# A change to a kernel

A Trainium2 kernel in raw Bass. Each change is traced through the code before it is run; then its result is given, and at the end why.

## The inputs

From the reference program:

~~~python
kernel_name = 'mk_lm_tower_d2_tok_ids512_r4_35aa5e'
~~~

The reference program's inputs, by name, type and shape:

~~~text
x: int32 [2, 1024]
L0_tok_emb_table: float32 [16, 89]
L0_tok_proj_w: float32 [528, 39]
L0_tok_proj_b: float32 [39]
L0_attn_W_in: float32 [128, 1536]
L0_attn_b_in: float32 [1536]
L0_attn_W_out: float32 [512, 128]
L0_attn_b_out: float32 [128]
L0_ffn_pin_w: float32 [256, 128]
L0_ffn_pin_b: float32 [128]
L0_ffn_router_w: float32 [128, 8]
L0_ffn_router_b: float32 [8]
L0_ffn_w1: float32 [8, 128, 512]
L0_ffn_b1: float32 [8, 512]
L0_ffn_w2: float32 [8, 512, 128]
L0_ffn_b2: float32 [8, 128]
L0_ffn_pout_w: float32 [128, 256]
L0_ffn_pout_b: float32 [256]
L0_ffn_ln_g: float32 [128]
L0_ffn_ln_b: float32 [128]
L1_ffn_expert_weights: float32 [1024, 2]
L1_ffn_expert_indices: int32 [1024, 2]
L1_ffn_w1: float32 [8, 128, 512]
L1_ffn_w2: float32 [8, 512, 128]
~~~

## The kernel

This version passes the check below. Parts that the changes do not touch are left out, as marked.

~~~python
from contextlib import ExitStack
import numpy as np
import concourse.bass as bass
from concourse import mybir
P = 128
B, L, D = 2, 1024, 128
VOCAB, D_EMB, D_STFT = 16, 89, 39
N_FFT, N_FREQ, N_FRAMES = 64, 33, 17
NFR = B * N_FRAMES
H, DK = 8, 64
LN_EPS = 1e-5
TB = L // P
NT = B * TB
HALF = 512
VOCAB_AT = 64
SEL_K = VOCAB_AT + VOCAB
VW = 96
# ... lines 18 to 20 left out
E, FF = 8, 512
FC = FF // P
RES = 8
M64 = L // 2 // RES
NYQ = B * RES * M64
NF = NYQ + B
FT = 9
C8 = float(np.sqrt(0.5))
POOL_CONSTS = 12
FAST = 256
DIVIDE_AT = 6
FOURIER_LOADS = 15
TILES = (FT, TB)
# ... lines 34 to 39 stand in the diff
F32R = mybir.dt.float32r
BF16 = mybir.dt.bfloat16
I32 = mybir.dt.int32
# ... lines 43 to 46 left out
def max_chunks():
    return [(j, c, min(HALF, P * (j + 1) - HALF * c)) for j in range(TB) for c in range(2)
            if P * (j + 1) > HALF * c]
def score_chunks():
    out = []
    for half in range(2):
        for i in range(TB):
            first = max(P * i, HALF * half)
            if first < HALF * (half + 1):
                out.append((half, i, first, HALF * (half + 1) - first))
    return out
def tower(nc, a, out):
# ... lines 59 to 63 left out
    with ExitStack() as ctx:
        def sb(name, shape, dt=F32):
            return ctx.enter_context(nc.sbuf_tensor(name, shape, dt))
        def sem(name):
            return ctx.enter_context(nc.semaphore(name))
        bank = [ctx.enter_context(nc.psum_tensor(f"bank{i}", [P, HALF], F32)) for i in range(8)]
# ... lines 70 to 74 left out
        ident = sb("ident", [P, P])
# ... lines 76 to 94 left out
        arena_r = sb("arena_r", [P, 8 * L], F32R)
# ... lines 96 to 99 left out
        query_hh = [arena_r[:, L * i:L * (i + 1)] for i in range(0, 2)]
        query_lm = [arena_r[:, L * i:L * (i + 1)] for i in range(2, 4)]
        key_hl = [arena_r[:, L * i:L * (i + 1)] for i in range(4, 6)]
        key_h1 = [arena_r[:, L * i:L * (i + 1)] for i in range(6, 8)]
        o_t = [part(16384 + 512 * i, HALF) for i in range(2)]
        tok_sel = part(8192, B * L)
        tok_tab = part(10240, D)
        seen = part(10368, VOCAB, NFR, rows=slice(0, N_FFT))
        re_sq = part(10912, VOCAB * NFR, rows=slice(0, N_FREQ))
        im_sq = part(11456, VOCAB * NFR, rows=slice(0, N_FREQ))
        mag = part(12000, VOCAB, NFR, rows=slice(0, N_FREQ))
        proj_w = part(12544, VOCAB, D_STFT, rows=slice(0, N_FREQ))
        proj_b = part(13184, D_STFT, rows=slice(0, NFR))
        dft64 = part(13248, 2, N_FREQ, rows=slice(0, N_FFT))
# ... lines 114 to 121 stand in the diff
        vocab_col = sb("vocab_col", [P, 1])
        w_head = sb("w_head", [P, P])
        w_head_hi = sb("w_head_hi", [P, P], F32R)
        w_head_lo = sb("w_head_lo", [P, P], F32R)
        b_head = sb("b_head", [P, 1])
        k_high_up = sb("k_high_up", [P, L], F32R)
        max_cols = sb("max_cols", [P, MAX_END])
        w_out = sb("w_out", [P, 4, D])
        b_out = sb("b_out", [P, D])
        mask_b = sb("mask_b", [P, P], BF16)
        ident_b = sb("ident_b", [P, P], BF16)
# ... lines 133 to 141 left out
        xf = part(5632, 2, NF)
        h_hi = arena_r[:, 0:FT * P]
        h_lo = arena_r[:, FT * P:2 * FT * P]
        hid_f = [part(8840 + 4104 * i, FC, NF) for i in range(2)]
        acc_f = part(17048, FT, D)
        moe_t = part(18200, FT * P)
        wsel_t = part(19352, FT * P, rows=slice(0, E))
# ... lines 149 to 152 left out
        p_2 = [part(8192 * i, TB, L) for i in range(2)]
        z_one = part(16384, NT, 130)
        hid_g = [part(4096 * i, FC, L) for i in range(2)]
        acc_g = part(18464, TB, D)
        fwd_single = sb("fwd_single", [P, 258])
        fwd_pair = sb("fwd_pair", [P, 6, 256])
        inverse = sb("inverse", [P, 14, P])
# ... lines 160 to 165 stand in the diff
        pin_b = sb("pin_b", [P, 1])
        router_w = sb("router_w", [P, E])
        router_b = sb("router_b", [P, E])
        b2 = sb("b2", [E, D])
# ... lines 170 to 173 left out
        expert_no = sb("expert_no", [P, E])
        logits = sb("logits", [P, FT, E])
        top8 = sb("top8", [P, FT, 8])
        idx8 = sb("idx8", [P, FT, 8], U32)
# ... lines 178 to 183 stand in the diff
        wsel_f = sb("wsel_f", [P, FT, E])
        gate_w = sb("gate_w", [P, TB, 2])
        gate_i = sb("gate_i", [P, TB, 2], I32)
        gate_no = sb("gate_no", [P, TB, 2])
        wsel_g = sb("wsel_g", [P, TB, E])
# ... lines 189 to 192 left out
        attn_loaded = sem("attn_loaded")
        w_head_loaded = sem("w_head_loaded")
        pool_const = sem("pool_const")
# ... lines 196 to 206 left out
        h_ready = sem("h_ready")
# ... lines 208 to 214 left out
        ln_lo_ready = sem("ln_lo_ready")
        consts_b = sem("consts_b")
        v_done = sem("v_done")
        v_ready = sem("v_ready")
# ... lines 219 to 223 left out
        k_low = sem("k_low")
        gate_passed = sem("gate_passed")
        q_moved = sem("q_moved")
        k_moved = sem("k_moved")
        k_moved_h1 = sem("k_moved_h1")
        w_v_split = sem("w_v_split")
# ... lines 230 to 240 left out
        b_v_out_done = sem("b_v_out_done")
        b_out_ready = sem("b_out_ready")
# ... lines 243 to 248 left out
        pad_cleared = sem("pad_cleared")
# ... lines 250 to 261 left out
        logits_ready = sem("logits_ready")
        top_ready = sem("top_ready")
        idx_ready = sem("idx_ready")
        gap_ready = sem("gap_ready")
        odds_ready = sem("odds_ready")
        route = sem("route")
# ... lines 268 to 274 stand in the diff
        of_ready = sem("of_ready")
        inv_done = sem("inv_done")
        comb_ready_a = sem("comb_ready_a")
# ... lines 278 to 291 left out
        acc_ready = [sem("acc_ready0"), sem("acc_ready1")]
        z_ready = sem("z_ready")
        scores2_done = sem("scores2_done")
        probs2_ready = sem("probs2_ready")
        pv2_done = sem("pv2_done")
        den2_ready = sem("den2_ready")
# ... lines 298 to 304 stand in the diff
        def spectrum(copy, eng, b, ready):
            grouped = xf[:, :, 0:NYQ].rearrange("p c (g m) -> p c g m", m=M64)
            eng.wait_ge(spec_done, 4 * b + 1)
            copy(grouped[:, :, b * RES, :], bank[4 * b][:, 0:2 * M64].rearrange("p (c m) -> p c m", c=2)).then_inc(ready, 1)
            copy(grouped[:, :, b * RES + 4, :], bank[4 * b][:, 256:256 + 2 * M64].rearrange("p (c m) -> p c m", c=2)).then_inc(ready, 1)
            copy(xf[:, :, NYQ + b:NYQ + b + 1], bank[4 * b][:, 2 * M64:2 * M64 + 2].unsqueeze(2)).then_inc(ready, 1)
            for r in range(1, 4):
                eng.wait_ge(spec_done, 4 * b + r + 1)
                pair = grouped[:, :, b * RES + r:b * RES + 9 - r:8 - 2 * r, :]
                copy(pair, bank[4 * b + r][:, 0:4 * M64].rearrange("p (k c m) -> p c k m", k=2, c=2)).then_inc(ready, 1)
        block = ctx.enter_context(nc.Block())
        @block.sync
        def _(sp):
# ... lines 318 to 327 left out
            sp.dma_start(ident[:], a["ident"]).then_inc(attn_loaded, 16)
            sp.dma_start(mask_f, a["mask"]).then_inc(attn_loaded, 16)
            sp.dma_start(w_v, a["w_v"]).then_inc(attn_loaded, 16)
            sp.dma_start(b_v, a["b_v"]).then_inc(attn_loaded, 16)
            sp.dma_start(w_out[:], a["w_out"].rearrange("(c p) d -> p c d", p=P)).then_inc(attn_loaded, 16)
            sp.dma_start(b_out[:], a["b_out"]).then_inc(attn_loaded, 16)
# ... lines 334 to 342 left out
            with sp.Fori(0, H - 1) as hd:
# ... lines 344 to 346 left out
                sp.wait_ge(k_low, hd * 4 + 4)
# ... lines 348 to 383 left out
        def _(pool):
# ... lines 385 to 421 left out
            pool.wait_ge(attn_loaded, 6 * 16)
            pool.tensor_copy(w_v_hi, w_v).then_inc(w_v_split, 1)
            pool.wait_ge(w_v_split, 1)
            pool.tensor_tensor(w_v_lo, w_v, w_v_hi, ALU.subtract).then_inc(w_v_split, 1)
# ... lines 426 to 433 left out
            def passed(sig, count, n, i, first=False):
# ... lines 435 to 437 left out
                pool.tensor_tensor(gate[:], zero[:], zero[:], ALU.add).then_inc(gate_passed, 1)
# ... lines 439 to 447 left out
            pool.wait_ge(v_ready, NT)
            copy_values(0, 0)
            pool.wait_ge(ln_ready, NT)
            pool.tensor_tensor(base[:], h[:], ln[:], ALU.add).then_inc(base_ready, 1)
            pool.wait_ge(base_ready, 1)
            pool.wait_ge(b_out_ready, 1)
            pool.tensor_tensor(base[:], base[:], b_out[:].unsqueeze(1).broadcast_to([P, NT, D]), ALU.add).then_inc(base_ready, 1)
# ... lines 455 to 462 left out
            def split_w1(n, i):
                pool.wait_ge(w1_loaded[i], (n - i) * 8 + 16)
                pool.tensor_tensor(w1_hi[i][:], w1[i][:], zero[:].broadcast_to([P, FF]), ALU.add).then_inc(w1_split, 1)
                pool.wait_ge(w1_split, n * 2 + 1)
                pool.tensor_tensor(w1_lo[i][:], w1[i][:], w1_hi[i][:], ALU.subtract).then_inc(w1_split, 1)
# ... lines 468 to 470 left out
            inverse_roots(3, 1)
            fill(h_hi[:, NF:FT * P], slice(0, P), zero, FT * P - NF).then_inc(pad_cleared, 1)
            pool.wait_ge(pad_cleared, 1)
# ... lines 474 to 479 stand in the diff
            pool.wait_ge(base_f_ready, 1)
            pool.tensor_tensor(base[:], base[:], ln_b[:].unsqueeze(1).broadcast_to([P, NT, D]), ALU.add).then_inc(base_f_ready, 1)
            with pool.Fori(0, E - 3, 2) as e:
# ... lines 483 to 485 left out
            for i in range(2):
                pool.wait_ge(hidden_done[0], (E - 1 + i) * GROUPS[0])
                split_w1(E + i, i)
# ... lines 489 to 499 left out
            with pool.Fori(0, E - 3, 2) as e:
                for i in range(2):
                    pool.wait_ge(hidden_done[1], (e + i) * GROUPS[1] + GROUPS[1])
                    split_w1(e + i + (E + 2), i)
        @block.scalar
        def _(act):
# ... lines 506 to 512 left out
            for i in range(4):
                act.wait_ge(tok_done, i + 1)
                act.copy(h[:, 4 * i:4 * i + 4, :], bank[i].rearrange("p (t d) -> p t d", d=D)).then_inc(h_ready, 1)
            def features_down(n, b):
                for i in range(2):
                    act.wait_ge(turned, 2 * n + i + 1)
                    first = b * L + HALF * i
                    act.copy(ln_hi[:, first:first + HALF], turn_bank(n, i)[:]).then_inc(ln_hi_ready, 1)
# ... lines 521 to 530 stand in the diff
                act.wait_ge(qk_done, n * 2 + c + 1)
                act.activation(query_hh[b][0:DK, cols], pj[c][0:DK, :], ACT.Identity, bias=b_head[0:DK, :]).then_inc(q_high, 1)
                if not first and c == 0:
                    act.wait_ge(k_moved, n * 16)
                    act.wait_ge(k_moved_h1, n * 16)
                act.activation(k_high_up[DK:P, cols], pj[c][DK:P, :], ACT.Identity, bias=b_head[DK:P, :]).then_inc(k_high, 1)
            def exp_head(hd, b, last=False):
                n = hd * B + b
                for c, (half, i, first, width) in enumerate(s_chunks):
                    if c == 0 or s_chunks[c - 1][0] != half:
                        act.wait_ge(pv_done[half], n + 1)
                    act.wait_ge(scores_done, n * NS + c + 1)
                    before = max(FAST - width, 0)
                    act.activation(p_t[:, s_first[c]:s_first[c] + width], st[c % 2][:, before:before + width], ACT.Exp, scale=DK ** -0.5).then_inc(probs_ready, 1)
# ... lines 545 to 558 stand in the diff
            exp_head(H - 1, 0, last=True)
            exp_head(H - 1, 1, last=True)
            for t in range(NT):
# ... lines 562 to 564 left out
                act.copy(o_t[t % 2], bank[t % 2][:]).then_inc(o_t_ready, 1)
            act.wait_ge(fourier_loaded, FOURIER_LOADS * 16)
            spectrum(act.copy, act, 0, spec_ready_a)
# ... lines 568 to 582 left out
            def hidden_rest(layer):
                hidden(layer, 1, 1)
                with act.Fori(0, E - 3, 2) as e:
                    for i in range(2):
                        act.wait_ge(expert_done[layer], (e + i) * TILES[layer] + TILES[layer])
                        hidden(layer, e + i + 2, i)
# ... lines 589 to 606 stand in the diff
            act.wait_ge(pad_cleared, 3)
            for b in range(B):
                features_down(2 + b, b)
                for c in range(2 * TB):
                    act.wait_ge(scores2_done, b * 2 * TB + c + 1)
                    act.activation(p_2[b][:, c % TB, HALF * (c // TB):HALF * (c // TB + 1)], bank[c % 2][:], ACT.Exp, bias=minus_shift[:]).then_inc(probs2_ready, 1)
            features_down(4, 0)
            hidden(1, 0, 0)
            hidden_rest(1)
        @block.vector
        def _(dve):
# ... lines 618 to 622 left out
            dve.scalar_tensor_tensor(out=re_sq, in0=re_sq, scalar=1e-33, in1=im_sq, op0=ALU.max, op1=ALU.add).then_inc(power_ready, 1)
            dve.wait_ge(tok_loaded, 4 * 16)
            dve.wait_ge(enc_done, 1)
            dve.tensor_tensor(tok_tab[0:NFR, D_EMB:D], bank[4][0:NFR, 0:D_STFT], proj_b, ALU.add).then_inc(tab_ready, 1)
            def statistics(n, b, rows=h):
                for t in range(b * TB, (b + 1) * TB):
                    dve.bn_stats(stats[:, t, :], rows[:, t, :]).then_inc(stats_done, 1)
# ... lines 630 to 634 left out
                dve.tensor_scalar(var_eps[:, tiles], mv[:, tiles, 1], LN_EPS, None, ALU.add).then_inc(var_ready, 1)
            def normalise(n, b):
                dve.wait_ge(rstd_ready, n + 1)
                for t in range(b * TB, (b + 1) * TB):
                    dve.tensor_scalar(ln[:, t, :], h[:, t, :], mv[:, t, 0:1], rstd[:, t:t + 1], ALU.subtract, ALU.mult).then_inc(ln_ready, 1)
            dve.wait_ge(h_ready, 2)
            def low_features(n, b):
                for i in range(2):
                    dve.wait_ge(ln_hi_ready, 2 * n + i + 1)
                    first = b * L + HALF * i
# ... lines 645 to 661 stand in the diff
                    cols = slice(HALF * c, HALF * (c + 1))
                    dve.wait_ge(q_high, n * 2 + c + 1)
                    dve.wait_ge(k_high, n * 2 + c + 1)
                    dve.scalar_tensor_tensor(out=query_lm[b][0:DK, cols], in0=pj[c][0:DK, :], scalar=b_head[0:DK, :], in1=query_hh[b][0:DK, cols], op0=ALU.add, op1=ALU.subtract).then_inc(q_low, 1)
                    dve.scalar_tensor_tensor(out=key_hl[b][DK:P, cols], in0=pj[c][DK:P, :], scalar=b_head[DK:P, :], in1=k_high_up[DK:P, cols], op0=ALU.add, op1=ALU.subtract).then_inc(k_low, 1)
# ... lines 667 to 682 left out
            def max_rows(hd, b):
                dve.wait_ge(max_turned, hd * B + b + 1)
                to = query_lm[b][MAX_AT:MAX_END, :].rearrange("p (t q) -> p t q", q=P)
                diagonal = ident[MAX_AT:MAX_END, MAX_AT:MAX_END].unsqueeze(2).broadcast_to([TB, TB, P])
# ... lines 687 to 696 left out
            def vector_head(hd, b, last=False):
                n_next = not (last and b == 1)
# ... lines 699 to 701 left out
                if n_next:
                    maxima(hd + b, 1 - b, DIVIDE_AT, NM)
                    max_rows(hd + b, 1 - b)
# ... lines 705 to 717 stand in the diff
            vector_head(H - 1, 0, last=True)
            vector_head(H - 1, 1, last=True)
            dve.wait_ge(base_ready, 2)
            def fold(b):
                dve.wait_ge(ln_ready, 2 * NT - TB + b * TB)
                x = ln[:, b * TB:(b + 1) * TB]
                dve.tensor_tensor(sum4[:, b], x[:, 0:4], x[:, 4:8], ALU.add).then_inc(fold1, 1)
                dve.tensor_tensor(dif4[:, b], x[:, 0:4], x[:, 4:8], ALU.subtract).then_inc(fold1, 1)
                dve.wait_ge(fold1, 2 * b + 2)
                dve.tensor_tensor(ev2[:, b], sum4[:, b, 0:2], sum4[:, b, 2:4], ALU.add).then_inc(fold2, 1)
                dve.tensor_tensor(od2[:, b], sum4[:, b, 0:2], sum4[:, b, 2:4], ALU.subtract).then_inc(fold2, 1)
                dve.tensor_tensor(dd[:, b], dif4[:, b, 1], dif4[:, b, 3], ALU.subtract).then_inc(fold2, 1)
                dve.tensor_tensor(gg[:, b], dif4[:, b, 1], dif4[:, b, 3], ALU.add).then_inc(fold2, 1)
                dve.wait_ge(fold2, 4 * b + 4)
                dve.tensor_tensor(y[:, 0, b], ev2[:, b, 0], ev2[:, b, 1], ALU.add).then_inc(y_ready, 1)
                dve.tensor_tensor(y[:, 1, b], ev2[:, b, 0], ev2[:, b, 1], ALU.subtract).then_inc(y_ready, 1)
                for i, (pair, sign, rest) in enumerate(((dd, C8, 0), (dd, -C8, 0), (gg, C8, 2), (gg, -C8, 2))):
                    dve.scalar_tensor_tensor(out=y[:, 2 + i, b], in0=pair[:, b], scalar=sign, in1=dif4[:, b, rest], op0=ALU.mult, op1=ALU.add).then_inc(y_ready, 1)
            def low_in(i):
# ... lines 737 to 739 left out
                dve.scalar_tensor_tensor(out=h_lo[:, cols], in0=bank[PIN_BANK[i]][:, 0:n], scalar=pin_b[:], in1=h_hi[:, cols], op0=ALU.add, op1=ALU.subtract).then_inc(h_lo_ready, 1)
            for b in range(B):
                for i in range(2 * b, 2 * b + 2):
                    dve.wait_ge(out_done, 4 * i + 4)
                    dve.tensor_tensor(h[:, 4 * i:4 * i + 4, :], bank[4 + i].rearrange("p (t d) -> p t d", d=D), base[:, 4 * i:4 * i + 4, :], ALU.add).then_inc(h_ready, 1)
                dve.wait_ge(h_ready, 6 + 2 * b)
                statistics(2 + b, b)
                normalise(2 + b, b)
                if b == 1:
                    low_in(0)
                fold(b)
# ... lines 751 to 756 stand in the diff
            dve.wait_ge(logits_ready, 1)
            for t in range(FT):
                dve.max(top8[:, t, :], logits[:, t, :]).then_inc(top_ready, 1)
            dve.wait_ge(top_ready, FT)
            dve.tensor_tensor(gap[:], top8[:, :, 1:2], top8[:, :, 0:1], ALU.subtract).then_inc(gap_ready, 1)
            for t in range(FT):
                dve.max_index(idx8[:, t, :], top8[:, t, :], logits[:, t, :]).then_inc(idx_ready, 1)
            dve.wait_ge(idx_ready, FT)
            dve.tensor_copy(choice[:], idx8[:, :, 0:2]).then_inc(route, 1)
            dve.wait_ge(odds_ready, 1)
            dve.tensor_scalar(odds1[:], odds[:], 1.0, None, ALU.add).then_inc(route, 1)
# ... lines 768 to 770 left out
            dve.tensor_tensor(share[:, :, 1:2], odds[:], share[:, :, 0:1], ALU.mult).then_inc(route, 1)
            dve.wait_ge(route, 4)
            def weights_of(chosen, shares, nt, to, sig, first, ready):
                numbers = expert_no[:].unsqueeze(1).broadcast_to([P, nt, E])
                for k in range(2):
                    dve.tensor_tensor(pick[k][:, 0:nt], numbers, chosen[:, :, k:k + 1].broadcast_to([P, nt, E]), ALU.is_equal).then_inc(sig, 1)
                for k in range(2):
                    dve.wait_ge(sig, first + k + 1)
                    dve.tensor_tensor(pick[k][:, 0:nt], pick[k][:, 0:nt], shares[:, :, k:k + 1].broadcast_to([P, nt, E]), ALU.mult).then_inc(sig, 1)
# ... lines 780 to 788 stand in the diff
                    dve.wait_ge(acc_ready[layer], e * nt + t + 1)
                    dve.wait_ge(expert_done[layer], e * nt + t + 1)
                    dve.scalar_tensor_tensor(out=acc[0:rows, t, :], in0=bank[2 + t % RING[layer]][0:rows, 0:D], scalar=wsel[0:rows, t, bass.ds(e, 1)], in1=acc[0:rows, t, :], op0=ALU.mult, op1=ALU.add).then_inc(acc_ready[layer], 1)
            dve.wait_ge(wsel_ready, 1)
            with dve.Fori(0, E) as e:
                accumulate(0, e, FT, acc_f, wsel_f)
            dve.tensor_copy(gate_no[:], gate_i[:]).then_inc(gates, 1)
            dve.wait_ge(gates, 1)
            weights_of(gate_no[:], gate_w[:], TB, wsel_g, gates, 1, wsel_ready)
            for b in range(B):
                got = [bank[2 * b + k].rearrange("p (r d) -> p r d", d=D) for k in range(2)]
                dve.wait_ge(of_done, 2 * b + 1)
                dve.tensor_tensor(of[:, b, 0], got[0][:, 0, :], pout_b[:, 0, :], ALU.add).then_inc(of_ready, 1)
                dve.tensor_tensor(of[:, b, 1:4], got[0][:, 1:4], pout_b[:, 1:2, :].broadcast_to([P, 3, D]), ALU.add).then_inc(of_ready, 1)
                dve.wait_ge(of_done, 2 * b + 2)
                dve.tensor_tensor(of[:, b, 4:8], got[1], pout_b[:, 1:2, :].broadcast_to([P, 4, D]), ALU.add).then_inc(of_ready, 1)
# ... lines 805 to 809 left out
            def unfold(b):
# ... lines 811 to 819 left out
                for j, (even, odd, scale) in enumerate(((e0, d0, 1.0), (e1, d1, C8), (e2, d2, 1.0), (e3, d3, -C8))):
                    dve.scalar_tensor_tensor(out=ot[:, b * TB + j], in0=odd, scalar=scale, in1=even, op0=ALU.mult, op1=ALU.add).then_inc(ot_ready, 1)
                    dve.scalar_tensor_tensor(out=ot[:, b * TB + j + 4], in0=odd, scalar=-scale, in1=even, op0=ALU.mult, op1=ALU.add).then_inc(ot_ready, 1)
                dve.wait_ge(ot_ready, 8 * b + 8)
            def add_back(n, b):
# ... lines 825 to 829 left out
                for t in tiles:
                    dve.wait_ge(ot_scaled, t + 1)
                    dve.scalar_tensor_tensor(out=h[:, t, :], in0=ot[:, t, :], scalar=rstd[:, t:t + 1], in1=base[:, t, :], op0=ALU.mult, op1=ALU.add).then_inc(h2_ready, 1)
# ... lines 833 to 842 left out
            def attended(t):
# ... lines 844 to 846 left out
                dve.scalar_tensor_tensor(out=h[:, t, :], in0=bank[2 + t % 4][:, 0:D], scalar=den2[:, t:t + 1], in1=h[:, t, :], op0=ALU.mult, op1=ALU.add).then_inc(h3_ready, 1)
# ... lines 848 to 859 left out
            for t in range(TB):
                dve.tensor_copy(acc_g[:, t, :], h[:, t, :]).then_inc(acc_ready[1], 1)
            dve.wait_ge(wsel_ready, 2)
# ... lines 863 to 865 left out
        def _(pe):
# ... lines 867 to 872 left out
            for v in range(VOCAB):
                mm = pe.matmul(bank[4][0:NFR, 0:D_STFT], mag[:, v, :], proj_w[:, v, :], start=(v == 0), stop=(v == VOCAB - 1))
            mm.then_inc(enc_done, 1)
            pe.wait_ge(tab_ready, 1)
            pe.wait_ge(sel_ready, 1)
            for t in range(NT):
                mm = pe.matmul(bank[t // 4][:, D * (t % 4):D * (t % 4 + 1)], tok_sel[:, P * t:P * (t + 1)], tok_tab, start=True, stop=True)
                if t % 4 == 3:
                    mm.then_inc(tok_done, 1)
# ... lines 882 to 885 left out
            def turn_rows(n, b, batch):
                for i in range(2):
                    if n >= 1:
                        pe.wait_ge(ln_lo_ready, 2 * n + i - 1)
                    for k in range(4):
                        t = b * TB + 4 * i + k
                        pe.wait_ge(ln_ready, TB * batch + 4 * i + k + 1)
                        mm = pe.transpose(turn_bank(n, i)[:, P * k:P * (k + 1)], ln[:, t, :], ident[:])
                    mm.then_inc(turned, 1)
            pe.wait_ge(attn_loaded, 6 * 16)
            for k in range(4):
                mm = pe.matmul(bank[7][:, 0:D], b_v[:, k, :], w_out[:, k, :], start=(k == 0), stop=(k == 3))
            mm.then_inc(b_v_out_done, 1)
            def project_v(t):
# ... lines 900 to 914 stand in the diff
                    pe.wait_ge(k_low, n * 2 + c - 1)
                    pe.wait_ge(q_low, n * 2 + c - 1)
                x = slice(b * L + HALF * c, b * L + HALF * (c + 1))
                product3(pj[c][:], (w_head_hi[:], w_head_lo[:]), (ln_hi[:, x], ln_lo[:, x])).then_inc(qk_done, 1)
            def score_rows(hd, b, m, first=False):
                n = hd * B + b
                j, c, width = m_chunks[m]
                if m == 0:
                    pe.wait_ge(k_low, n * 2 + 2)
                    pe.wait_ge(q_moved, n * 16 + 16)
                    pe.wait_ge(k_moved, n * 16 + 16)
                if m == 0 and not first:
                    pe.wait_ge(max_row_ready, n)
                elif m >= 2 or not first:
                    pe.wait_ge(rows_used, n * NM + m - 1)
                to = sm[m % 2]
                on_diag = P * j < HALF * c + width and P * j >= HALF * c
                cols = max(width, FAST)
                mm = pe.matmul(to[:, 0:cols], query_hh[b][:, P * j:P * (j + 1)], key_hl[b][:, HALF * c:HALF * c + cols], start=True, stop=not on_diag)
                if on_diag:
                    mm = pe.matmul(to[:, width - P:width], ident_b[:], mask_b[:], start=False, stop=True)
                mm.then_inc(rows_done, 1)
            def turn_maxima(hd, b):
                pe.wait_ge(max_ready, hd * B + b + 1)
                pe.transpose(sm[0][0:MAX_END, 0:P], max_cols[:], ident[:]).then_inc(max_turned, 1)
            def scores(hd, b, c):
# ... lines 941 to 951 left out
                mm = pe.matmul(to, key_hl[b][:, keys], query_hh[b][:, queries], start=False, stop=not on_diag)
                if on_diag:
                    mm = pe.matmul(st[c % 2][:, before:before + P], mask_b[:], ident_b[:], start=False, stop=True)
                mm.then_inc(scores_done, 1)
            def weigh(hd, b, j):
# ... lines 957 to 964 left out
                for i in range(j + 1):
                    c = chunk_of[half, i]
                    at = s_first[c] + P * j - s_chunks[c][2]
                    mm = pe.matmul(pv[half][:, VW * (j % 4):VW * (j % 4 + 1)], p_t[:, at:at + P], v_head[b][:, i, :], start=(i == 0), stop=(i == j))
                if j % 4 == 3:
                    mm.then_inc(pv_done[half], 1)
            def tensor_head(hd, b, last=False):
                final = last and b == 1
                def rows(m):
# ... lines 974 to 979 left out
                for j in range(3):
                    weigh(hd, b, j)
                    scores(hd, b, j + 2)
                    rows(j + 2)
                scores(hd, b, 5)
                weigh(hd, b, 3)
                rows(5)
                for c in range(6, NS):
                    scores(hd, b, c)
                    rows(c)
                if not last:
                    if b == 0:
                        pe.wait_ge(w_head_split, hd * 2 + 4)
                    project(hd + 1, b, 0)
                weigh(hd, b, 4)
                if not final:
                    turn_maxima(hd + b, 1 - b)
                if not last:
# ... lines 998 to 1016 stand in the diff
            with pe.Fori(0, H - 1) as hd:
                tensor_head(hd, 0)
                tensor_head(hd, 1)
            tensor_head(H - 1, 0, last=True)
            tensor_head(H - 1, 1, last=True)
            def turn_heads(t):
# ... lines 1023 to 1025 left out
                for k in range(4):
                    mm = pe.transpose(bank[t % 2][:, P * k:P * (k + 1)], o_all[:, t, P * k:P * (k + 1)], ident[:])
                mm.then_inc(o_turned, 1)
            turn_heads(0)
            for t in range(NT):
# ... lines 1031 to 1033 left out
                for k in range(4):
                    mm = pe.matmul(bank[4 + t // 4][:, D * (t % 4):D * (t % 4 + 1)], o_t[t % 2][:, P * k:P * (k + 1)], w_out[:, k, :], start=(k == 0), stop=(k == 3))
                mm.then_inc(out_done, 1)
            pe.wait_ge(fourier_loaded, FOURIER_LOADS * 16)
            def transform(b):
                pe.wait_ge(h_ready, 6 + 2 * b)
# ... lines 1040 to 1052 left out
            def up(layer, e, i, g, first=False):
                c, k = g % FC, g // FC
                x_hi, x_lo = ((h_hi, h_lo), (ln_hi, ln_lo))[layer]
                if g == 0:
                    pe.wait_ge(w1_split, (e + layer * E) * 2 + 2)
# ... lines 1058 to 1063 left out
                product3(bank[g % 2][:, 0:n], (w1_hi[i][:, w], w1_lo[i][:, w]), (x_hi[:, x], x_lo[:, x])).then_inc(hidden_done[layer], 1)
            def down(layer, e, i, t):
                if t == 0:
                    pe.wait_ge(hidden_ready[layer], e * GROUPS[layer] + GROUPS[layer])
                    pe.wait_ge(w2_loaded[i], (e - i + layer * E) * 8 + 16)
                pe.wait_ge(acc_ready[layer], (e + 1) * TILES[layer] + t + 1 - RING[layer])
                hid = (hid_f if layer == 0 else hid_g)[i]
                rows = 2 if layer == 0 and t == FT - 1 else P
                for c in range(FC):
                    mm = pe.matmul(bank[2 + t % RING[layer]][0:rows, 0:D], hid[:, c, P * t:P * t + rows], w2[i][:, c, :], start=(c == 0), stop=(c == FC - 1))
                mm.then_inc(expert_done[layer], 1)
# ... lines 1075 to 1077 left out
            def experts(layer):
                def step(e, i, last=False):
                    for g in range(max(GROUPS[layer], TILES[layer])):
                        if g < GROUPS[layer] and not last:
# ... lines 1082 to 1087 stand in the diff
                step(E - 2, 0)
                step(E - 1, 1, last=True)
            def route(tiles):
                for t in tiles:
                    rows = slice(P * t, P * (t + 1))
                    pe.matmul(bank[4][:, ROUTER_AT + E * t:ROUTER_AT + E * (t + 1)], h_lo[:, rows].bitcast(F32), router_w[:], start=True, stop=False)
                    mm = pe.matmul(bank[4][:, ROUTER_AT + E * t:ROUTER_AT + E * (t + 1)], h_hi[:, rows].bitcast(F32), router_w[:], start=False, stop=True)
                mm.then_inc(router_done, 1)
# ... lines 1096 to 1102 left out
            project_in(1)
            project_in(2)
            pe.wait_ge(h_lo_ready, 3)
# ... lines 1106 to 1128 stand in the diff
                for r in range(RES):
                    to, at = bank[2 * b + r // 4], D * (r % 4)
                    rows = moe_t[:, (b * RES + r) * M64:(b * RES + r + 1) * M64]
                    pe.matmul(to[0:M64, at:at + D], rows, pout_w[:, 0, :], start=True, stop=True)
                    mm = pe.matmul(to[M64:P, at:at + D], rows, pout_w[:, 1, :], start=True, stop=True)
                    if r == 0:
                        mm = pe.matmul(to[M64:M64 + 1, at:at + D], moe_t[:, NYQ + b:NYQ + b + 1], pout_w[:, 0, :], start=True, stop=True)
                    if r % 4 == 3:
                        mm.then_inc(of_done, 1)
            plan = [[(0, 0)], [(1, 4)]] + [[(2 + 4 * (r - 1) + 2 * k + s, (r, 8 - r)[s]) for s in range(2)] for r in range(1, 4) for k in range(2)]
            for b in range(B):
                pe.wait_ge(of_ready, 3 * b + 3)
                for o, terms in enumerate(plan):
                    for n, (table, r) in enumerate(terms):
                        mm = pe.matmul(bank[4 + 2 * b + o // 4][:, D * (o % 4):D * (o % 4 + 1)], inverse[:, table, :], of[:, b, r], start=(n == 0), stop=(n == len(terms) - 1))
                    if o % 4 == 3:
                        mm.then_inc(inv_done, 1)
# ... lines 1146 to 1154 left out
            def weigh2(b, j):
# ... lines 1156 to 1160 left out
                for i in range(TB):
                    mm = pe.matmul(bank[2 + t % 4][:, 0:D + 1], p_2[b][:, i, P * j:P * (j + 1)], z_one[:, b * TB + i, 0:D + 1], start=(i == 0), stop=(i == TB - 1))
                mm.then_inc(pv2_done, 1)
            pe.wait_ge(ln_lo_ready, 6)
            for c in range(TB):
                scores2(0, c)
            for n in range(2 * B):
                if n == 1:
# ... lines 1169 to 1171 left out
                    pe.wait_ge(ln_lo_ready, 8)
# ... lines 1173 to 1233 left out
def layouts(x):
# ... lines 1235 to 1243 left out
    rows = lambda v: np.tile(np.asarray(v).reshape(1, -1), (P, 1))
# ... lines 1245 to 1277 left out
~~~

## The check

Each version is built for the chip and then run in the instruction-level simulator with its race detector on. The run must end, and the outputs must be finite and agree with the reference within bounds. A version can fail by a data race, a semaphore race, a deadlock, NaN or inf, wrong values, a read of memory that it has not written, or a refusal by the build. The simulator fills memory that was never written with NaN and refuses most reads of bytes that still belong to an earlier tile.

## Change 1, to the kernel above

~~~diff
--- before.py
+++ after.py
@@ -34,6 +34,8 @@
 PARTS = (((0, HALF), (HALF, HALF // 2), (HALF * 3 // 2, NF - HALF * 3 // 2)), ((0, HALF), (HALF, HALF)))
 GROUPS = (FC * 3, FC * 2)
 PIN_BANK = (2, 3, 2)
+WSEL_BANK = (6, 7, 5)
+MOE_BANK = (0, 1, 5)
 ROUTER_AT = 384
 RING = (3, 4)
 F32 = mybir.dt.float32
@@ -114,8 +116,6 @@
         w_v = part(16384, H * DK)
         b_v = part(16896, 4, P)
         mask_f = part(17408, P)
-        w_v_hi = arena_r[:, L:L + HALF]
-        w_v_lo = arena_r[:, L + HALF:2 * L]
         ids_i = part(14016, B * L, rows=slice(VOCAB_AT, SEL_K)).bitcast(I32)
         frames_i = part(16064, NFR, rows=slice(0, N_FFT)).bitcast(I32)
         vocab_row = sb("vocab_row", [N_FFT, VOCAB])
@@ -160,6 +160,7 @@
         w1 = [sb(f"w1_{i}", [P, FF]) for i in range(2)]
         w1_hi = [sb(f"w1_hi_{i}", [P, FF], F32R) for i in range(2)]
         w1_lo = [sb(f"w1_lo_{i}", [P, FF], F32R) for i in range(2)]
+        w_v_hi, w_v_lo = w1_hi[0][:], w1_lo[0][:]
         w2 = [sb(f"w2_{i}", [P, FC, D]) for i in range(2)]
         b1 = [sb(f"b1_{i}", [P, FC]) for i in range(2)]
         pin_w = sb("pin_w", [P, 2, D])
@@ -178,6 +179,7 @@
         choice = sb("choice", [P, FT, 2])
         gap = sb("gap", [P, FT, 1])
         odds = sb("odds", [P, FT, 1])
+        euler = sb("euler", [P, FT, 1])
         odds1 = sb("odds1", [P, FT, 1])
         share = sb("share", [P, FT, 2])
         pick = [sb(f"pick{i}", [P, FT, E]) for i in range(2)]
@@ -268,7 +270,6 @@
         wsel_ready = sem("wsel_ready")
         wsel_turned = sem("wsel_turned")
         wsel_t_ready = sem("wsel_t_ready")
-        bias_done = sem("bias_done")
         moe_turned = sem("moe_turned")
         moe_t_ready = sem("moe_t_ready")
         of_done = sem("of_done")
@@ -298,7 +299,7 @@
         h3_ready = sem("h3_ready")
         gates = sem("gates")
         def v_bank(t):
-            return t % 4 + 4 * (t // TB)
+            return ((2, 3, 6, 7), (4, 5, 6, 7))[t // TB][t % 4]
         def turn_bank(n, i):
             return bank[(4 if n <= B else 6) + i]
         pj, sm, st, pv = bank[0:2], bank[2:4], bank[4:6], bank[6:8]
@@ -474,6 +475,11 @@
             fill(h_lo[:, NF:FT * P], slice(0, P), zero, FT * P - NF).then_inc(pad_cleared, 1)
             pool.wait_ge(pad_cleared, 2)
             pool.memset(minus_shift[:], -D / 2).then_inc(pad_cleared, 1)
+            pool.wait_ge(pad_cleared, 3)
+            pool.memset(euler[:], float(np.e)).then_inc(pad_cleared, 1)
+            pool.wait_ge(pad_cleared, 4)
+            pool.wait_ge(gap_ready, 1)
+            pool.tensor_tensor(odds[:], euler[:], gap[:], ALU.pow).then_inc(odds_ready, 1)
             pool.wait_ge(ln_ready, 2 * NT)
             pool.wait_ge(fourier_loaded, FOURIER_LOADS * 16)
             pool.tensor_tensor(base[:], h[:], ln[:], ALU.add).then_inc(base_f_ready, 1)
@@ -521,10 +527,6 @@
             def copy_v(t):
                 act.wait_ge(v_done, t + 1)
                 act.copy(v_all[:, t, :], bank[v_bank(t)][:]).then_inc(v_ready, 1)
-            features_down(0, 0)
-            for t in range(TB):
-                copy_v(t)
-            features_down(1, 1)
             def queries_keys(hd, b, c, first=False):
                 n = hd * B + b
                 cols = slice(HALF * c, HALF * (c + 1))
@@ -545,14 +547,18 @@
                 if not last:
                     for c in range(2):
                         queries_keys(hd + 1, b, c)
+            features_down(0, 0)
             act.wait_ge(w_head_loaded, 32)
             act.wait_ge(pool_const, POOL_CONSTS)
             for c in range(2):
                 queries_keys(0, 0, c, first=True)
+            for t in range(TB):
+                copy_v(t)
+            features_down(1, 1)
+            for c in range(2):
+                queries_keys(0, 1, c)
             for t in range(TB, NT):
                 copy_v(t)
-            for c in range(2):
-                queries_keys(0, 1, c)
             with act.Fori(0, H - 1) as hd:
                 exp_head(hd, 0)
                 exp_head(hd, 1)
@@ -589,18 +595,16 @@
             hidden(0, 0, 0, range(FC))
             project_in(1)
             project_in(2)
-            act.wait_ge(gap_ready, 1)
-            act.activation(odds[:], gap[:], ACT.Exp).then_inc(odds_ready, 1)
             hidden(0, 0, 0, range(FC, GROUPS[0]))
+            hidden_rest(0)
             for i in range(3):
                 act.wait_ge(wsel_turned, i + 1)
                 n = min(4, FT - 4 * i) * P
-                act.copy(wsel_t[:, 4 * i * P:4 * i * P + n], bank[4 + i][0:E, 0:n]).then_inc(wsel_t_ready, 1)
-            hidden_rest(0)
+                act.copy(wsel_t[:, 4 * i * P:4 * i * P + n], bank[WSEL_BANK[i]][0:E, 0:n]).then_inc(wsel_t_ready, 1)
             for i in range(3):
                 act.wait_ge(moe_turned, i + 1)
                 n = min(4 * P, NF - 4 * i * P)
-                act.copy(moe_t[:, 4 * i * P:4 * i * P + n], bank[i][:, 0:n]).then_inc(moe_t_ready, 1)
+                act.copy(moe_t[:, 4 * i * P:4 * i * P + n], bank[MOE_BANK[i]][:, 0:n]).then_inc(moe_t_ready, 1)
             for b in range(B):
                 act.wait_ge(inv_done, 2 * b + 1)
                 act.copy(comb[:, b, 0:4], bank[4 + 2 * b].rearrange("p (o d) -> p o d", d=D)).then_inc(comb_ready_a, 1)
@@ -645,17 +649,11 @@
                     cols = slice(first, first + HALF)
                     dve.tensor_tensor(ln_lo[:, cols], turn_bank(n, i)[:], ln_hi[:, cols], ALU.subtract).then_inc(ln_lo_ready, 1)
             statistics(0, 0)
-            normalise(0, 0)
             dve.wait_ge(h_ready, 4)
             statistics(1, 1)
+            normalise(0, 0)
+            normalise(1, 1)
             low_features(0, 0)
-            normalise(1, 1)
-            dve.wait_ge(b_v_out_done, 1)
-            dve.tensor_tensor(b_out[:], bank[7][:, 0:D], b_out[:], ALU.add).then_inc(b_out_ready, 1)
-            low_features(1, 1)
-            dve.wait_ge(attn_loaded, 6 * 16)
-            dve.tensor_copy(mask_b[:], mask_f).then_inc(consts_b, 1)
-            dve.tensor_copy(ident_b[:], ident[:]).then_inc(consts_b, 1)
             def low_parts(hd, b):
                 n = hd * B + b
                 for c in range(2):
@@ -705,13 +703,19 @@
                 if not last:
                     low_parts(hd + 1, b)
                 divide(hd, b, 1)
+            dve.wait_ge(pool_const, POOL_CONSTS)
+            low_parts(0, 0)
+            dve.wait_ge(b_v_out_done, 1)
+            dve.wait_ge(attn_loaded, 6 * 16)
+            dve.tensor_tensor(b_out[:], bank[7][:, 0:D], b_out[:], ALU.add).then_inc(b_out_ready, 1)
+            dve.tensor_copy(mask_b[:], mask_f).then_inc(consts_b, 1)
+            dve.tensor_copy(ident_b[:], ident[:]).then_inc(consts_b, 1)
             for half in range(2):
                 dve.memset(o_scale[:, 4 * half:4 * half + 4], 1.0).then_inc(o_ready[half], 1)
-            dve.wait_ge(pool_const, POOL_CONSTS)
-            low_parts(0, 0)
+            low_features(1, 1)
+            low_parts(0, 1)
             maxima(0, 0, 0, NM)
             max_rows(0, 0)
-            low_parts(0, 1)
             with dve.Fori(0, H - 1) as hd:
                 vector_head(hd, 0)
                 vector_head(hd, 1)
@@ -751,6 +755,7 @@
             spectrum(dve.tensor_copy, dve, 1, spec_ready_v)
             low_in(1)
             low_in(2)
+            dve.memset(acc_f, 0.0).then_inc(acc_ready[0], FT)
             dve.wait_ge(fourier_loaded, FOURIER_LOADS * 16)
             dve.wait_ge(router_done, 2)
             dve.tensor_tensor(logits[:], bank[4][:, ROUTER_AT:ROUTER_AT + FT * E].rearrange("p (t e) -> p t e", e=E), router_b[:].unsqueeze(1).broadcast_to([P, FT, E]), ALU.add).then_inc(logits_ready, 1)
@@ -780,9 +785,6 @@
                 dve.wait_ge(sig, first + 4)
                 dve.tensor_tensor(to[:], pick[0][:, 0:nt], pick[1][:, 0:nt], ALU.add).then_inc(ready, 1)
             weights_of(choice[:], share[:], FT, wsel_f, route, 4, wsel_ready)
-            for t in range(FT):
-                dve.wait_ge(bias_done, t + 1)
-                dve.tensor_copy(acc_f[:, t, :], bank[2 + 5 * (t % 2)][:, 0:D]).then_inc(acc_ready[0], 1)
             def accumulate(layer, e, nt, acc, wsel):
                 for t in range(nt):
                     rows = 2 if layer == 0 and t == FT - 1 else P
@@ -900,15 +902,12 @@
                 pe.wait_ge(ln_lo_ready, t // 4 + 1)
                 if t % TB >= 4:
                     pe.wait_ge(v_ready, t - 3)
+                elif t == 3:
+                    pe.wait_ge(b_out_ready, 1)
                 elif t >= TB:
-                    pe.wait_ge(b_out_ready, 1)
+                    pe.wait_ge(v_ready, TB)
+                    pe.wait_ge(ln_lo_ready, 4)
                 product3(bank[v_bank(t)][:], (ln_hi[:, P * t:P * (t + 1)], ln_lo[:, P * t:P * (t + 1)]), (w_v_hi, w_v_lo)).then_inc(v_done, 1)
-            turn_rows(0, 0, 0)
-            pe.wait_ge(h_ready, 4)
-            pe.wait_ge(w_v_split, 2)
-            for t in range(TB):
-                project_v(t)
-            turn_rows(1, 1, 1)
             def project(hd, b, c, first=False):
                 n = hd * B + b
                 if not first:
@@ -998,19 +997,27 @@
                     project(hd + 1, b, 1)
                 for j in range(5, TB):
                     weigh(hd, b, j)
-            pe.wait_ge(v_ready, TB)
+            turn_rows(0, 0, 0)
+            pe.wait_ge(h_ready, 4)
             pe.wait_ge(w_head_split, 2)
+            for c in range(2):
+                pe.wait_ge(ln_lo_ready, c + 1)
+                project(0, 0, c, first=True)
+            pe.wait_ge(w_v_split, 2)
+            for t in range(TB):
+                project_v(t)
+            turn_rows(1, 1, 1)
             pe.wait_ge(pool_const, POOL_CONSTS)
             pe.wait_ge(consts_b, 2)
             for c in range(2):
-                project(0, 0, c, first=True)
+                pe.wait_ge(ln_lo_ready, B + c + 1)
+                project(0, 1, c)
+            pe.wait_ge(v_ready, TB)
             for m in range(NM):
+                score_rows(0, 0, m, first=True)
                 if m < TB:
                     project_v(TB + m)
-                score_rows(0, 0, m, first=True)
             pe.wait_ge(v_ready, NT)
-            for c in range(2):
-                project(0, 1, c)
             for c in range(2):
                 pe.matmul(pv[c][:, 0:P], ident_b[:], ident_b[:], start=True, stop=True).then_inc(pv_done[c], 1)
             turn_maxima(0, 0)
@@ -1082,6 +1089,10 @@
                             up(layer, e + 1, 1 - i, g)
                         if g < TILES[layer]:
                             down(layer, e, i, g)
+                        if last and layer == 0 and g == 0:
+                            turn_weights()
+                        if last and layer == 0 and g == 3:
+                            expert_biases()
                 with pe.Fori(0, E - 3, 2) as e:
                     step(e, 0)
                     step(e + 1, 1)
@@ -1106,23 +1117,25 @@
             pe.wait_ge(pad_cleared, 2)
             route(range(TB // 2, FT))
             first_up(0, *range(FC, GROUPS[0]))
-            pe.wait_ge(wsel_ready, 1)
-            for t in range(FT):
-                mm = pe.transpose(bank[4 + t // 4][0:E, P * (t % 4):P * (t % 4 + 1)], wsel_f[:, t, :], ident[:])
-                if t % 4 == 3 or t == FT - 1:
-                    mm.then_inc(wsel_turned, 1)
-            pe.wait_ge(wsel_t_ready, 3)
-            for t in range(FT):
-                if t >= 2:
-                    pe.wait_ge(acc_ready[0], t - 1)
-                pe.matmul(bank[2 + 5 * (t % 2)][:, 0:D], wsel_t[:, P * t:P * (t + 1)], b2[:], start=True, stop=True).then_inc(bias_done, 1)
-            pe.wait_ge(acc_ready[0], FT)
+            def turn_weights():
+                pe.wait_ge(wsel_ready, 1)
+                for t in range(FT):
+                    mm = pe.transpose(bank[WSEL_BANK[t // 4]][0:E, P * (t % 4):P * (t % 4 + 1)], wsel_f[:, t, :], ident[:])
+                    if t % 4 == 3 or t == FT - 1:
+                        mm.then_inc(wsel_turned, 1)
+            def expert_biases():
+                pe.wait_ge(wsel_t_ready, 3)
+                for i in range(3):
+                    n = min(HALF, NF - HALF * i)
+                    pe.matmul(bank[MOE_BANK[i]][:, 0:n], b2[:], wsel_t[:, HALF * i:HALF * i + n], start=True, stop=False)
+            pe.wait_ge(logits_ready, 1)
             experts(0)
             pe.wait_ge(acc_ready[0], FT * (E + 1))
             for t in range(FT):
                 rows = 2 if t == FT - 1 else P
-                mm = pe.transpose(bank[t // 4][:, P * (t % 4):P * (t % 4) + rows], acc_f[0:rows, t, :], ident[0:rows, 0:rows])
-                if t % 4 == 3 or t == FT - 1:
+                ends = t % 4 == 3 or t == FT - 1
+                mm = pe.matmul(bank[MOE_BANK[t // 4]][:, P * (t % 4):P * (t % 4) + rows], acc_f[0:rows, t, :], ident[0:rows, 0:rows], start=False, stop=ends)
+                if ends:
                     mm.then_inc(moe_turned, 1)
             pe.wait_ge(moe_t_ready, 3)
             for b in range(B):
~~~

### Trace

1. Hunks in order.
- Constants `WSEL_BANK = (6, 7, 5)` and `MOE_BANK = (0, 1, 5)`.
- `w_v_hi`, `w_v_lo` leave `arena_r[:, L:2L]` (the bytes of `query_hh[1]`) for `w1_hi[0]`, `w1_lo[0]`.
- New `euler` [P, 9, 1]; `bias_done` removed; `v_bank` gives (2,3,6,7), then (4,5,6,7).
- Pool: `euler` memset (`pad_cleared` 4), then `pow` into `odds`.
- Scalar: start order changed; Exp dropped; `wsel_t` copies moved behind `hidden_rest(0)`; bank tables used.
- Vector: both normalises before `low_features(0, 0)`; `low_parts(0, 0)` before the `b_out` block; `low_parts(0, 1)` before `maxima`; `acc_f` memset adds FT to `acc_ready[0]`; bias copies gone.
- PE: `project_v` guards, start order, `turn_weights` and `expert_biases` inside the last expert step, final transposes replaced by accumulating matmuls.

2. `w_v` split. `w1_hi[0]` is [P, 512] F32R and `w_v` has H*DK = 512 columns, so shapes agree. Can `split_w1` overwrite it while `project_v` still reads? Pool passes `pool.wait_ge(v_ready, NT)` before `split_w1` is even defined, and `v_ready` = 16 follows every `v_done`. That line closes it. Nothing of `w_v` is left in `query_hh[1]`, so the early write by `queries_keys(0, 1, c)` meets no reader of weights.

3. PE start, banks. `turn_rows(0,0,0)` writes banks 4, 5. `wait_ge(h_ready, 4)` frees banks 0 to 3 from the token copies. `project(0,0,c)` writes banks 0, 1. `project_v` t=0,1,2 writes 2, 3, 6. At t=3 bank 7 still holds the `b_v` product; `elif t == 3: pe.wait_ge(b_out_ready, 1)` waits for Vector's read. t=4..7 wait `v_ready` 1..4, the earlier user of the same bank. `turn_rows(1,1,1)` reuses 4, 5 behind `ln_lo_ready` 1 and 2.

4. Can the t=3 wait deadlock? Vector reaches `b_out` after `low_parts(0, 0)`, which needs `q_high` and `k_high` 1, 2. Scalar issues `queries_keys(0,0,c)` straight after `features_down(0, 0)`, needing `qk_done` 1, 2. PE issues those projections before `project_v`, waiting for `h_ready` 4, `ln_lo_ready` 1, 2 and the head weight split. Vector emits those in `low_features(0, 0)`. The chain is acyclic. `normalise(1, 1)` ahead of it needs `rstd_ready` 2, fed by `statistics(1, 1)`, already issued; the Pool side of that is in omitted lines.

5. Batch 1. `project(0,1,0)` waits `k_low` and `q_low` 1; c=1 waits 2, so `pj` is drained. `ln_lo_ready` 3, 4 come from `low_features(1, 1)`, needing Scalar's `features_down(1, 1)`, placed after copies 0..7, which PE has produced. Does Scalar overwrite `k_high_up` while Vector still reads it? Its `qk_done` 3 follows PE's `k_low` wait, and `k_moved` 16 and `k_moved_h1` 16 cover the DMAs. That closes.

6. Score interleave. `score_rows(0,0,0)` writes bank 2, last held by value tile 4; `pe.wait_ge(v_ready, TB)` precedes it. `project_v(8)` uses bank 4 behind `ln_lo_ready` 4; t=10, 11 use 6, 7 behind `v_ready` 8; t=12..15 wait 9..12. From m=2 PE waits `rows_used`. Vector reaches `maxima` after `low_parts(0, 1)`, whose projections are already issued. Scalar's `copy_v(8..)` follows `queries_keys(0,1,c)`, which needs no score. No cycle. Banks 4 to 7 then pass to `st` and `pv` behind `v_ready` NT.

7. Pool `pow`. `pad_cleared` goes 1, 2, 3, 4 with a wait each, so `euler` has landed. `gap_ready` 1 needs `router_done` 2, whose PE waits include `pad_cleared` 2, given earlier. Both operands are SBUF fp32 [P,9,1], so Pool's lack of PSUM access does not matter. e**gap equals the old Exp. `pow` on this engine is not among the printed uses and the Trainium skill does not say whether it is accepted; this remains a small risk. The delayed `base` update on Pool still follows `ln_ready` 2*NT, and its later weight splits do not feed the gap.

8. `acc_f` memset. Range 17048 to 18200. `o_t[1]` ends at 17408, but its PE reads ended before Vector's `out_done` 16. `b_v` and `mask_f` were used long before. `hid_f[1]` = 12944 + 4104 = 17048 ends exactly at the start. The increment is FT = 9 in one go. The Trainium skill's key constraints give compute increments as 1, and no other printed compute increment exceeds 1; the count nevertheless works if carried as written. First `down` needs 9+0+1-3 = 7, t=2 needs 9, t=3 needs 10, met by Vector's first accumulate. The final value is 9 + 72 = 81 = `FT * (E + 1)`.

9. Early start of experts. `down` writes banks 2, 3, 4. Bank 4 holds router sums until Vector's add; the new `pe.wait_ge(logits_ready, 1)` orders it. Banks 2 and 3 are covered by `h_lo_ready` 3. The weights are needed only in Vector's accumulate and PE's `turn_weights`, both behind `wsel_ready` 1.

10. Last step, e=7. g=0: `down` waits `hidden_ready[0]` = 96, so all reads of banks 0 and 1 are over. `turn_weights` writes 6, 7, 5. Scalar, past `hidden_rest(0)`, whose last `expert_done` wait is for expert 5, copies 512, 512 and 128 columns. `expert_biases` waits `wsel_t_ready` 3, then writes banks 0, 1 with 512 columns and bank 5 with NF-1024 = 2. Bank 5's transpose was read before that wait ended.

11. Do the accumulating matmuls keep the bias? PSUM page of the Trainium skill: without `first_mm` a matmul adds where the written bit is set, and a `first_mm` clears a whole bank's bits on the quadrants it writes. After the bias, remaining `down` calls start only in banks 2, 3, 4. The bits for 512, 512 and 2 columns on all four quadrants stay set. `acc_f` as stationary (K=rows, M=128) against `ident` gives its transpose; the bias `b2` stationary against `wsel_t` gives [D, token], the same layout. t=8 adds 2 rows on bank 5 columns 0:2. Only the last slice carries stop, as the score code also stops on a mask subrange.

12. Afterwards banks 0..3 are rewritten behind `moe_t_ready` 3 and `acc_ready` 81, and inverse sums in 4..7 come behind the same waits. `acc_g` (18464 on) overlaps `wsel_t`, but is written much later. Whether the DMA queue reloads `b2`, now read later, is in omitted lines.

13. Weighing. No printed line gives a race, cycle or wrong value. The riskiest new access is the bias held in banks 0, 1, 5 through the last `down` calls, closed by `RING[0]` = 3 limiting those to banks 2 to 4 and by `wsel_t_ready` 3. What remains is the increment of 9 and `pow` at build, and unseen DMA waits. The forecast is a pass.

Verdict before the run: it passes the check (chance of passing: 77 in 100).

### Result

The version passed the check.

## Why change 1 passed

A near version failed with a data race:

~~~text
PsumBankConflict: PSUM bank conflict (core 0): PE WRITE(bank2) and the earlier Activation READ(bank2) both use PSUM bank 2, partitions 0-31, and nothing orders them: the earlier instruction is Activation instruction #20 and engine PE is only synchronized with Activation instructions through #19.
Prior Instruction I-559 : ACT TensorCopy wait:S[v_done]>=5 out=[dt.float32@arena_set+2048:[[22528, 128], [1, 512]]] in=[dt.float32@bank2_set:[[512, 128], [1, 512]]]  update:S[v_ready]++1
[cut]
~~~

From that version to this one (the hunks that bear on the fault; 16 others are left out):

~~~diff
--- before.py
+++ after.py
@@ -1011,5 +1010,8 @@
             pe.wait_ge(pool_const, POOL_CONSTS)
             pe.wait_ge(consts_b, 2)
-            pe.wait_ge(k_low, 2)
+            for c in range(2):
+                pe.wait_ge(ln_lo_ready, B + c + 1)
+                project(0, 1, c)
+            pe.wait_ge(v_ready, TB)
             for m in range(NM):
                 score_rows(0, 0, m, first=True)
~~~

Bank 2 changes hands at startup. `v_bank(4)` is 2, so `copy_v(4)` reads bank 2 on Scalar, and the next PE writer is `score_rows(0, 0, 0)`, because `sm` is `bank[2:4]`. The code keeps them apart with `pe.wait_ge(v_ready, TB)` before the score loop: 8 is reached only after copies 0 to 7, and copy 4 is the fifth.

The near version had only `pe.wait_ge(k_low, 2)` there. Its last wait on the value copies was `pe.wait_ge(v_ready, t - 3)` at t = 7, which is 4. That covers copies 0 to 3, which matches "only synchronized with Activation instructions through #19". The prior instruction, #20, waits `v_done` >= 5 and reads bank 2, so it is `copy_v(4)`. The message does not print the PE writer; it is likely the first score matmul.

The passing version also projects batch 1 first. `ln_lo_ready` 3 comes after `features_down(1, 1)`, which Scalar issues after all eight copies, so the chain gives a second, indirect order.

The deciding rule is the message's: two engines on one PSUM bank and partitions need an order. The PSUM page agrees, and adds that such a collision is a hardware error on the chip. The near version on a chip was not run.

The trace in hindsight. The forecast was right. Step 6 decided it: it named bank 2, value tile 4 and `pe.wait_ge(v_ready, TB)`, which fits the near version's message: it prints bank 2 and the copy of tile 4, but not the PE writer. Step 13 ranks the bias in banks 0, 1 and 5 as riskiest, while the near run broke at the bank 2 handover that step 6 had closed.

The result settles, for the build and simulator only, that Pool `pow` and the increment of `FT` = 9 are accepted. The late read of `b2` and the Pool side of `rstd_ready` rested on left-out lines; no fault was reported there.

To carry over. When value projections and score rows are reordered or given new PSUM banks, find for each bank the last engine read of the old tenant and check that the next PE writer waits for that copy's count, or for something that follows it (as `ln_lo_ready` 3 does here), not just for its own operands.
